# Expert loop of the MoE half: hidden-activation ring deepened to three and moved, down product and row accumulation run one step later

A Trainium2 kernel in raw Bass, reviewed for correctness before it was run.

## The reference

~~~python
import numpy as np
import jax
import jax.numpy as jnp
def _softmax(x, axis=-1):
    return jax.nn.softmax(x, axis=axis)
def _gelu(x):
    return jax.nn.gelu(x, approximate=True)
def _silu(x):
    return jax.nn.silu(x)
def _sigmoid(x):
    return jax.nn.sigmoid(x)
def _layernorm(x, axis=-1, eps=1e-05):
    m = jnp.mean(x, axis=axis, keepdims=True)
    v = jnp.var(x, axis=axis, keepdims=True)
    return (x - m) / jnp.sqrt(v + eps)
def _scatter_add(tgt, idx, src, axis=0):
    return tgt.at[idx].add(src)
def _segment_sum(src, seg, n):
    return jax.ops.segment_sum(src, seg, n)
kernel_name = 'mk_sandwich_d1_jaxref_r8_13f8a5'
def setup_inputs(seed: int=0):
    np.random.seed(seed)
    _w = jnp.asarray
    def _L0_attn_setup():
        import jax, jax.numpy as jnp
        import numpy as np
        HEADS, DIM_HEAD, LANDMARKS, PINV_ITERS = (8, 64, 32, 6)
        WQK_DIM = 32
        CONV_K = 33
        def moore_penrose_pinv(x, iters):
            I = jnp.eye(x.shape[-1], dtype=x.dtype)
            abs_x = jnp.abs(x)
            scale = jnp.max(abs_x.sum(-1)) * jnp.max(abs_x.sum(-2))
            z = jnp.swapaxes(x, -1, -2) / scale
            for _ in range(iters):
                xz = x @ z
                z = 0.25 * z @ (13 * I - xz @ (15 * I - xz @ (7 * I - xz)))
            return z
        def nystrom_attention(x, qkv_w, out_w, out_b, conv_w):
            b, n, d = x.shape
            h, dh, m = (HEADS, DIM_HEAD, LANDMARKS)
            scale = dh ** (-0.5)
            qkv = x @ qkv_w
            q, k, v = jnp.split(qkv, 3, axis=-1)
            split = lambda t: t.reshape(b, n, h, dh).transpose(0, 2, 1, 3)
            q, k, v = (split(q) * scale, split(k), split(v))
            l = n // m
            q_l = q.reshape(b, h, m, l, dh).mean(axis=3)
            k_l = k.reshape(b, h, m, l, dh).mean(axis=3)
            attn1 = jax.nn.softmax(jnp.einsum('bhid,bhjd->bhij', q, k_l), axis=-1)
            attn2 = jax.nn.softmax(jnp.einsum('bhid,bhjd->bhij', q_l, k_l), axis=-1)
            attn3 = jax.nn.softmax(jnp.einsum('bhid,bhjd->bhij', q_l, k), axis=-1)
            attn2_inv = moore_penrose_pinv(attn2, PINV_ITERS)
            out = attn1 @ (attn2_inv @ (attn3 @ v))
            pad = CONV_K // 2
            res = jax.lax.conv_general_dilated(v, conv_w, window_strides=(1, 1), padding=((pad, pad), (0, 0)), dimension_numbers=('NCHW', 'OIHW', 'NCHW'), feature_group_count=h)
            out = out + res
            out = out.transpose(0, 2, 1, 3).reshape(b, n, h * dh)
            return out @ out_w + out_b
        def _reference_tuple_inner(dense, adj_rows, adj_cols, adj_vals, wq, wk, wv_w, wv_b, qkv_w, out_w, out_b, conv_w):
            b, n, d = dense.shape
            xg = nystrom_attention(dense, qkv_w, out_w, out_b, conv_w)
            enc = xg[0] + dense
            q = enc @ wq
            k = enc @ wk
            scores = jnp.einsum('bid,bjd->bij', q, k) / jnp.sqrt(jnp.float32(WQK_DIM))
            data = scores[0]
            contrib = adj_vals * data[adj_rows, adj_cols]
            A_raw = jax.ops.segment_sum(contrib, adj_rows, num_segments=n)
            alpha = jax.nn.softmax(A_raw)
            value = dense @ wv_w + wv_b
            xl = alpha[:, None] * value
            wei = jax.nn.sigmoid(-xl)
            sw = wei * wei
            xo = xl * 2 * sw + 2 * enc * (1 - sw)
            return (xo, A_raw)
        key = jax.random.key(seed)
        ks = jax.random.split(key, 12)
        n, d, E = (1024, 128, 16384)
        inner = HEADS * DIM_HEAD
        s = lambda fan: (1.0 / np.sqrt(fan)).astype(np.float32) if isinstance(fan, np.ndarray) else np.float32(1.0 / np.sqrt(fan))
        return {'dense': jax.random.normal(ks[0], (1, n, d), jnp.float32), 'adj_rows': jax.random.randint(ks[1], (E,), 0, n), 'adj_cols': jax.random.randint(ks[2], (E,), 0, n), 'adj_vals': jax.random.uniform(ks[3], (E,), jnp.float32), 'wq': jax.random.normal(ks[4], (d, WQK_DIM), jnp.float32) * s(d), 'wk': jax.random.normal(ks[5], (d, WQK_DIM), jnp.float32) * s(d), 'wv_w': jax.random.normal(ks[6], (d, d), jnp.float32) * s(d), 'wv_b': jnp.zeros((d,), jnp.float32), 'qkv_w': jax.random.normal(ks[7], (d, 3 * inner), jnp.float32) * s(d), 'out_w': jax.random.normal(ks[8], (inner, d), jnp.float32) * s(inner), 'out_b': jnp.zeros((d,), jnp.float32), 'conv_w': jax.random.normal(ks[9], (HEADS, 1, CONV_K, 1), jnp.float32) * s(CONV_K)}
    _L0_attn_in = _L0_attn_setup()
    def _L0_ffn_setup():
        import jax, jax.numpy as jnp
        import numpy as np
        B, L, D = (4, 64, 128)
        E, TOP_K = (16, 4)
        F = 4 * D
        key = jax.random.key(seed)
        ks = jax.random.split(key, 6)
        scale = 0.02
        return {'x': jax.random.normal(ks[0], (B, L, D), jnp.float32), 'keys': jax.random.normal(ks[1], (E, D), jnp.float32), 'w1': jax.random.normal(ks[2], (E, F, D), jnp.float32) * scale, 'b1': jnp.zeros((E, F), jnp.float32), 'w2': jax.random.normal(ks[3], (E, D, F), jnp.float32) * scale, 'b2': jnp.zeros((E, D), jnp.float32), 'rw': jax.random.normal(ks[4], (E, D), jnp.float32) * scale, 'rb': jnp.zeros((E,), jnp.float32)}
    _L0_ffn_in = _L0_ffn_setup()
    _d = {'L0_attn_dense': _L0_attn_in['dense'], 'L0_attn_adj_rows': _L0_attn_in['adj_rows'], 'L0_attn_adj_cols': _L0_attn_in['adj_cols'], 'L0_attn_adj_vals': _L0_attn_in['adj_vals'], 'L0_attn_wq': _L0_attn_in['wq'], 'L0_attn_wk': _L0_attn_in['wk'], 'L0_attn_wv_w': _L0_attn_in['wv_w'], 'L0_attn_wv_b': _L0_attn_in['wv_b'], 'L0_attn_qkv_w': _L0_attn_in['qkv_w'], 'L0_attn_out_w': _L0_attn_in['out_w'], 'L0_attn_out_b': _L0_attn_in['out_b'], 'L0_attn_conv_w': _L0_attn_in['conv_w'], 'L0_ffn_keys': _L0_ffn_in['keys'], 'L0_ffn_w1': _L0_ffn_in['w1'], 'L0_ffn_b1': _L0_ffn_in['b1'], 'L0_ffn_w2': _L0_ffn_in['w2'], 'L0_ffn_b2': _L0_ffn_in['b2'], 'L0_ffn_rw': _L0_ffn_in['rw'], 'L0_ffn_rb': _L0_ffn_in['rb']}
    _x0 = _d['L0_attn_dense']
    _d['L0_attn_dense'] = jax.random.normal(jax.random.fold_in(jax.random.key(seed), 1), (8, 512, 128), dtype=_x0.dtype)
    del _x0
    return _d
def reference(L0_attn_dense, L0_attn_adj_rows, L0_attn_adj_cols, L0_attn_adj_vals, L0_attn_wq, L0_attn_wk, L0_attn_wv_w, L0_attn_wv_b, L0_attn_qkv_w, L0_attn_out_w, L0_attn_out_b, L0_attn_conv_w, L0_ffn_keys, L0_ffn_w1, L0_ffn_b1, L0_ffn_w2, L0_ffn_b2, L0_ffn_rw, L0_ffn_rb):
    def _L0_attn_ref(dense, adj_rows, adj_cols, adj_vals, wq, wk, wv_w, wv_b, qkv_w, out_w, out_b, conv_w):
        import jax, jax.numpy as jnp
        import numpy as np
        HEADS, DIM_HEAD, LANDMARKS, PINV_ITERS = (8, 64, 32, 6)
        WQK_DIM = 32
        CONV_K = 33
        def moore_penrose_pinv(x, iters):
            I = jnp.eye(x.shape[-1], dtype=x.dtype)
            abs_x = jnp.abs(x)
            scale = jnp.max(abs_x.sum(-1)) * jnp.max(abs_x.sum(-2))
            z = jnp.swapaxes(x, -1, -2) / scale
            for _ in range(iters):
                xz = x @ z
                z = 0.25 * z @ (13 * I - xz @ (15 * I - xz @ (7 * I - xz)))
            return z
        def nystrom_attention(x, qkv_w, out_w, out_b, conv_w):
            b, n, d = x.shape
            h, dh, m = (HEADS, DIM_HEAD, LANDMARKS)
            scale = dh ** (-0.5)
            qkv = x @ qkv_w
            q, k, v = jnp.split(qkv, 3, axis=-1)
            split = lambda t: t.reshape(b, n, h, dh).transpose(0, 2, 1, 3)
            q, k, v = (split(q) * scale, split(k), split(v))
            l = n // m
            q_l = q.reshape(b, h, m, l, dh).mean(axis=3)
            k_l = k.reshape(b, h, m, l, dh).mean(axis=3)
            attn1 = jax.nn.softmax(jnp.einsum('bhid,bhjd->bhij', q, k_l), axis=-1)
            attn2 = jax.nn.softmax(jnp.einsum('bhid,bhjd->bhij', q_l, k_l), axis=-1)
            attn3 = jax.nn.softmax(jnp.einsum('bhid,bhjd->bhij', q_l, k), axis=-1)
            attn2_inv = moore_penrose_pinv(attn2, PINV_ITERS)
            out = attn1 @ (attn2_inv @ (attn3 @ v))
            pad = CONV_K // 2
            res = jax.lax.conv_general_dilated(v, conv_w, window_strides=(1, 1), padding=((pad, pad), (0, 0)), dimension_numbers=('NCHW', 'OIHW', 'NCHW'), feature_group_count=h)
            out = out + res
            out = out.transpose(0, 2, 1, 3).reshape(b, n, h * dh)
            return out @ out_w + out_b
        def _reference_tuple_inner(dense, adj_rows, adj_cols, adj_vals, wq, wk, wv_w, wv_b, qkv_w, out_w, out_b, conv_w):
            b, n, d = dense.shape
            xg = nystrom_attention(dense, qkv_w, out_w, out_b, conv_w)
            enc = xg[0] + dense
            q = enc @ wq
            k = enc @ wk
            scores = jnp.einsum('bid,bjd->bij', q, k) / jnp.sqrt(jnp.float32(WQK_DIM))
            data = scores[0]
            contrib = adj_vals * data[adj_rows, adj_cols]
            A_raw = jax.ops.segment_sum(contrib, adj_rows, num_segments=n)
            alpha = jax.nn.softmax(A_raw)
            value = dense @ wv_w + wv_b
            xl = alpha[:, None] * value
            wei = jax.nn.sigmoid(-xl)
            sw = wei * wei
            xo = xl * 2 * sw + 2 * enc * (1 - sw)
            return (xo, A_raw)
        return _reference_tuple_inner(dense, adj_rows, adj_cols, adj_vals, wq, wk, wv_w, wv_b, qkv_w, out_w, out_b, conv_w)[0]
    def _L0_ffn_ref(x, keys, w1, b1, w2, b2, rw, rb):
        import jax, jax.numpy as jnp
        import numpy as np
        B, L, D = (4, 64, 128)
        E, TOP_K = (16, 4)
        F = 4 * D
        diff = x[:, :, None, :] - keys
        dist2 = jnp.sum(diff * diff, axis=-1)
        logits = -dist2 + jnp.einsum('bld,ed->ble', x, rw) + rb
        topv, topi = jax.lax.top_k(logits, TOP_K)
        w = jax.nn.softmax(topv, axis=-1)
        hidden = jax.nn.gelu(jnp.einsum('bld,efd->blef', x, w1) + b1, approximate=False)
        exp_out = jnp.einsum('blef,edf->bled', hidden, w2) + b2
        sel = jnp.take_along_axis(exp_out, topi[..., None], axis=2)
        fused = jnp.sum(w[..., None] * sel, axis=2)
        return fused
    x = L0_attn_dense
    x = x + _layernorm(_L0_attn_ref(_layernorm(x, axis=-1), L0_attn_adj_rows, L0_attn_adj_cols, L0_attn_adj_vals, L0_attn_wq, L0_attn_wk, L0_attn_wv_w, L0_attn_wv_b, L0_attn_qkv_w, L0_attn_out_w, L0_attn_out_b, L0_attn_conv_w), axis=-1)
    x = x + _layernorm(_L0_ffn_ref(_layernorm(x, axis=-1), L0_ffn_keys, L0_ffn_w1, L0_ffn_b1, L0_ffn_w2, L0_ffn_b2, L0_ffn_rw, L0_ffn_rb), axis=-1)
    return x
_drawn_inputs = setup_inputs
def setup_inputs(seed=0):
    import zlib
    import numpy as np
    out = dict(_drawn_inputs(seed))
    spreads = {'L0_attn_wv_b': (0.0, 0.8),
     'L0_attn_out_b': (0.0, 0.1),
     'L0_ffn_b1': (0.0, 0.1),
     'L0_ffn_b2': (0.0, 0.1),
     'L0_ffn_rb': (0.0, 0.8)}
    factors = {'L0_attn_adj_vals': 3.797,
     'L0_attn_wq': 4.042,
     'L0_attn_wk': 4.391,
     'L0_attn_wv_w': 3.844,
     'L0_ffn_rw': 2.833}
    for name, (base, spread) in spreads.items():
        noise = np.random.default_rng([zlib.crc32(name.encode()), seed]).standard_normal(out[name].shape)
        drawn = base * np.exp(spread * noise) if base else spread * noise
        out[name] = jnp.asarray(drawn.astype(out[name].dtype))
    for name, factor in factors.items():
        out[name] = (out[name] * factor).astype(out[name].dtype)
    return out
~~~

## The kernel before

This version passed the check below.

Parts that the change does not touch are left out, as marked.

~~~python
import concourse.bass as bass
from concourse import mybir
from contextlib import ExitStack
def sandwich_kernel(nc, dense, adj_rows, adj_cols, adj_vals, wq, wk, wv_w, wv_b, qkv_w, wq_t, wk_t, out_w, out_b,
                    conv_pad, keys_t, w1_t, b1_t, w2_t, b2, rw_t, rb, out):
    fp32 = mybir.dt.float32
    bf16 = mybir.dt.bfloat16
    fp16 = mybir.dt.float16
    i32 = mybir.dt.int32
    ALU = mybir.AluOpType
    ACT = mybir.ActivationFunctionType
    AX = mybir.AxisListType
    P = 128
    B, N, D = dense.shape
    NT = N // P
    T = B * NT
    H, DH, L = 8, 64, 32
    LW = N // L
    HG = P // L
    HP = H // 2
    G2 = H // HG
    PINV = 6
    KC = 33
    HALO = KC // 2
    WIN = P + 2 * HALO
    BAND_CUTS = [min(N, H * WIN - c) for c in range(0, H * WIN, N)]
    EDGES = adj_rows.shape[0]
    EC = EDGES // P
    EG = 8
    EACT = 2
    NG = EC // EG
    QK = wq.shape[1]
    NS = 3
    E, TOPK = keys_t.shape[1], 4
    F = w1_t.shape[2]
    FC = F // P
    EPS = 1e-5
    S = 2
    TS = T // S
    JT = TS * TOPK
    NI = JT + E - 1
    JALL, IALL = S * JT, S * NI
    XW = D + 2 * E
    RING = 8
    SLOTS = 32
    LEAD = 3
    BEHIND = 36
    GRP = 4
    XR = 24
    PACE = 12
    XSEM = 12
    WR = 4
    BEHIND_2 = 13
    HB = [4, 2]
    POOL_PRE = NT + 1
    LANES_ACT = TS - 2
    ctx = ExitStack()
    with ctx:
        def sb(name, shape, dt=fp32):
            return ctx.enter_context(nc.sbuf_tensor(name, shape, dt))
        def sem(name):
            return ctx.enter_context(nc.semaphore(name))
# ... lines 63 to 86 left out
        BT = P // E
# ... lines 88 to 107 left out
        EDGE_OC, EDGE_OR = EDGES // 2, EDGES // 2 + NT * EG * P
        WB = F + FC
        shared = sb("shared", [P, max(EDGE_OR + EG * N, E * (WB + FC * D))])
        colb = shared[:, 0:EDGE_OC].bitcast(fp16)
        oh_c = shared[:, EDGE_OC:EDGE_OR].bitcast(bf16).rearrange("p (a c n) -> p a c n", a=2, c=NT)
        oh_r = shared[:, EDGE_OR:EDGE_OR + EG * N].bitcast(bf16).rearrange("p (a j n) -> p a j n", a=2, j=EG)
        EDGE_OR1 = EDGE_OR + EG * N // 2
        qlT, klT = [shared[:, EDGE_OR1 + i * HP * B * L:EDGE_OR1 + (i + 1) * HP * B * L]
                    .rearrange("p (c n) -> p c n", c=HP) for i in range(2)]
        p1 = xnT[:, 2 * N:4 * N].rearrange("p (a j) -> p a j", j=L)
        p3 = xnT[:, 4 * N:6 * N].rearrange("p (g n) -> p g n", g=G2)
        p3T = xnT[:, 6 * N:8 * N].rearrange("p (g t n) -> p g t n", g=G2, t=NT)
        band_up = shared[:, EDGE_OC:EDGE_OC + H * WIN].rearrange("p (h m) -> p h m", h=H)
        outT = shared[:, EDGE_OR1:EDGE_OR1 + NT * N].rearrange("p (c n) -> p c n", c=NT)
        w2_sb = shared[:, E * WB:E * (WB + FC * D)].rearrange("p (e c d) -> p e c d", e=E, c=FC)
        BH = B // S
        XL = 2 * BH * D
        xl = [m[:, a:a + n * XL // 2].rearrange("p (a b d) -> p a b d", a=n, b=BH)
              for m, a, n in ((xnT, 0, 2), (shared, WR * WB, NT))]
        sg = [m[:, a:a + 2 * XL].rearrange("p (a b d) -> p a b d", a=NT, b=BH)
              for m, a in ((xnT, XL), (shared, WR * WB + 2 * XL))]
        TE = TS * E
        att = sb("att", [P, 7, N])
# ... lines 131 to 159 left out
        col_dram = nc.dram_tensor("col_dram", [EDGES], fp16, kind="Internal").ap()
# ... lines 161 to 185 left out
        YW = 2 * D
# ... lines 187 to 198 left out
        iota_p = sb("iota_p", [P, 1])
        blk_cmp = sb("blk_cmp", [P, E])
        blk_exp = sb("blk_exp", [P, 1])
        exp_row = sb("exp_row", [1, 2 * P], i32)
        xd = [nc.dram_tensor(f"xd{h}", [P * TS, XW], fp32, kind="Internal").ap() for h in range(S)]
        yd = nc.dram_tensor("yd", [TOPK * P * T, D], fp32, kind="Internal").ap()
        xT_ring = xnT[:, 0:2 * N].rearrange("p (a n) -> p a n", a=2)
        xrow = xnT[:, 2 * N:2 * N + TS * XW].rearrange("p (t w) -> p t w", w=XW)
        tot, cum = [xnT[:, 7 * N + i * TE:7 * N + (i + 1) * TE].rearrange("p (e t) -> p e t", e=E) for i in range(2)]
        HOT = TOPK * P // 2
        hot_lane, hot_tile, away = [[
            m[:, a:a + n * k * w // 2].bitcast(fp16).rearrange("p (a k n) -> p a k n", a=n, k=k)
            for n, (m, a) in zip(ns, at)] for ns, k, w, at in (
                (HB, TOPK, P, ((early, 0), (xnT, 0))),
                ((TS, HB[1]), TOPK, JT, ((early, 3 * SLOTS * D // 2), (xnT, HB[1] * HOT))),
                (HB, 1, P, ((early, HB[0] * HOT), (xnT, 7 * N))))]
        khots = attf[:, 2 * TE:(2 + TOPK) * TE].rearrange("p (k t e) -> p k t e", k=TOPK, t=TS)
        khot_pos = xnT[:, 0:TOPK * TE].rearrange("p (k t e) -> p k t e", k=TOPK, t=TS)
        scaled = xnT[:, 2 * N:2 * N + TS * D].rearrange("p (t d) -> p t d", d=D)
        part_of = [early[:, 2 * N + k * TE:2 * N + (k + 1) * TE].rearrange("p (t e) -> p t e", t=TS) for k in range(TOPK)]
        xgT = early[:, 0:SLOTS * D].rearrange("p (a d) -> p a d", a=SLOTS)
        yg = early[:, SLOTS * D:2 * SLOTS * D].rearrange("p (a d) -> p a d", a=SLOTS)
        idx_src, idx_dst = [early[:, 2 * SLOTS * D + i * JALL:2 * SLOTS * D + (i + 1) * JALL].bitcast(mybir.dt.uint32)
                            for i in range(2)]
        valf = value[:, :, :].rearrange("p t d -> p (t d)")
        work = [0]
        def of_work(width):
            work[0] += width
            return valf[:, work[0] - width:work[0]]
        xg = shared[:, WR * WB:WR * WB + XR * XW].rearrange("p (a d) -> p a d", a=XR)
        hT = of_work(2 * F).rearrange("p (a f) -> p a f", a=2)
        own_f = of_work(SLOTS * 2 * E)
        own = own_f.rearrange("p (a n) -> p a n", a=SLOTS)
        zero_r = attf[:, 3 * TOPK * YW + TE:3 * TOPK * YW + 2 * TE]
        w1_now = shared[:, 0:WR * WB].rearrange("p (a f) -> p a f", a=WR)
        w1b = nc.dram_tensor("w1b", [P, E, WB], fp32, kind="Internal").ap()
        mask = [attf[:, 3 * TOPK * YW - JT * E // 2:3 * TOPK * YW].bitcast(bf16).rearrange("p (j e) -> p j e", e=E),
                sb("mask_1", [P, JT, E], bf16)]
        gT = pinv_c[:, 2 * WB + JALL:2 * WB + JALL + TE].rearrange("p (q n) -> p q n", n=P)
        YCHUNKS = TS * D // YW
        yk = shared[:, 0:TOPK * TS * D].rearrange("p (k n) -> p k n", k=TOPK)
        YCUTS = [b * NT for b in range(BH + 1)]
        Y_PE = (1, 3)
        khot = [k0, k1, k2, k3]
        topf = idx_f[:, 0, :].rearrange("p (t k) -> p t k", t=T)
        gsum = p1m
        bank = [ctx.enter_context(nc.psum_tensor(f"bank{i}", [P, 512], fp32)) for i in range(8)]
        x_in = [sem(f"x_in{i}") for i in range(4)]
        wv_in, wqkv_in, wt_in, encw_in, band_in = [sem(s) for s in (
            "wv_in", "wqkv_in", "wt_in", "encw_in", "band_in")]
        edge_in, col_moved, ffnc_in = [sem(s) for s in ("edge_in", "col_moved", "ffnc_in")]
        w_in = sem("w_in")
        const_step, const_ready = sem("const_step"), sem("const_ready")
        dve_step, act_step = sem("dve_step"), sem("act_step")
        stat_ready, std_ready, xn_ready, xnT_ps, xnT_ready, val_ps, val_ready, xl_ready = [sem(s) for s in (
            "stat_ready", "std_ready", "xn_ready", "xnT_ps", "xnT_ready", "val_ps", "val_ready", "xl_ready")]
        xl_ps, ql_ps, ql_ready, kl_ps, kl_ready, v_ps, v_ready = [sem(s) for s in (
            "xl_ps", "ql_ps", "ql_ready", "kl_ps", "kl_ready", "v_ps", "v_ready")]
        a2_ps, row_shift, row_exp = [sem(s) for s in ("a2_ps", "row_shift", "row_exp")]
        r_ps, r1_ready, r3_ready, s3_ps, s3_max, p3_ready, p3T_ps, p3T_ready, a3v_ps, a3v_ready = [sem(s) for s in (
            "r_ps", "r1_ready", "r3_ready", "s3_ps", "s3_max", "p3_ready", "p3T_ps", "p3T_ready", "a3v_ps", "a3v_ready")]
# ... lines 260 to 284 left out
        xg_in, y_out = [[sem(f"{s}{i}") for i in range(n)] for s, n in (("xg_in", XSEM), ("y_out", RING))]
        xgT_ps, xgT_ready, up_ps, h_ready, down_ps, y_ready = [sem(s) for s in (
            "xgT_ps", "xgT_ready", "up_ps", "h_ready", "down_ps", "y_ready")]
        w1_in = [sem(f"w1_in{s}") for s in range(WR)]
        yk_in, pool_done = [sem(f"yk_in{i}") for i in range(3 + len(YCUTS) - 1)], sem("pool_done")
        out_ready, out_done = sem("out_ready"), sem("out_done")
        block = ctx.enter_context(nc.Block())
        def tok(t):
            return slice(t * P, (t + 1) * P)
        def loaded(b):
            return min(b, 2 + b // 4)
        def freed(eng, sem, count):
            if count > 0:
                eng.wait_ge(sem, count)
        def step_of(n):
            return n // JT * NI + n % JT
        def tile_at(i):
            return i // NI * JT + min(i % NI, JT - 1)
        def brought(i):
            if i < NI:
                return min(JT, tile_at(i) + 2 + min(i, LEAD)) + min(max(0, i - LIST_STEP - 3), 2 + LEAD)
            return min(JALL, tile_at(i) + 2 + LEAD)
        def hots_of(i):
            j = i - HOT_STEP
            return TS + j // 3 * 2 + j % 3 if 0 <= j < 3 * TS // 2 and j % 3 < 2 else None
        HOT_STEP, LIST_STEP = 44, 69
        def x2T_bank(b):
            return bank[b % 2] if b < BH else bank[5]
        def bias_bank(q):
            return bank[2 + 4 * (q % 2)] if q < 4 else bank[4]
        def expert(eng, i):
            at = i // NI * P + i % NI
            _, e = nc.values_load_multi_w_load_instructions(
                exp_row[0:1, at:at + 1], engines=[eng.engine], min_val=0, max_val=E - 1,
                skip_runtime_bounds_check_because="the row is clamped to 0..E-1 when it is made")
            return e[0]
        def slot_of(i, e):
            return (i // NI * JT + i % NI - e) & (SLOTS - 1)
        def over_b(ap, t):
            return ap[:, :, :].rearrange("p (b t) d -> p t b d", t=NT)[:, t, :, :]
# ... lines 325 to 328 left out
        def yk_at(h, c):
            return (yk_in[c % 3], 16 * (c // 3 + 1)) if h == 0 else (yk_in[3 + c], 16)
        def stored(h):
            return yd.rearrange("(k s p t) d -> s p k (t d)", k=TOPK, s=S, p=P)[h, :, :, :]
        def act_lane(t):
            return t < LANES_ACT or t >= TS
        def act_lanes(t):
            return t + 1 if t < LANES_ACT else LANES_ACT + max(0, t + 1 - TS)
        def of_pair(r, o):
            return r.rearrange("p (c o l) -> p c o l", o=2, l=L)[:, :, o, :]
        def last_sum(t):
            c = t // NT - BH
            if c not in Y_PE:
                return xn[:, t, :]
            return bank[3 if t >= T - NT // 2 else Y_PE.index(c)][:, tok(t % NT)]
        def xnT_of(b):
            return (xnT_odd if b % 2 else xnT_ready, b // 2 + 1)
        def hot_slot(t):
            return t if t < TS else t % HB[1]
        @block.sync
        def _(sp):
# ... lines 350 to 371 left out
            sp.dma_start(w1b[:, :, 0:F], w1_t).then_inc(w_in, 16)
            sp.dma_start(w1b[:, :, F:WB], b1_t).then_inc(w_in, 16)
            sp.wait_ge(colT_ready, 1)
            sp.dma_start(col_dram.rearrange("(c e) -> c e", e=P), colT[:, :]).then_inc(col_moved, 16)
# ... lines 376 to 381 left out
            sp.wait_ge(alpha_ps, 1)
            sp.dma_start(w2_sb, w2_t).then_inc(w_in, 16)
            def store_rows(h):
                sp.wait_ge(xn_ready, B + (h + 1) * BH)
# ... lines 386 to 392 left out
            def first_weights(i):
                e = expert(sp, i)
                freed(sp, h_ready, i - WR + 1)
                sp.dma_start(w1_now[:, i % WR, :], w1b[:, bass.ds(e, 1), :].rearrange("p a f -> p (a f)"))\
                  .then_inc(w1_in[i % WR], 16)
            def finish(i):
                j = i - NI - 16
# ... lines 400 to 428 left out
        def _(pool):
# ... lines 430 to 506 left out
            def rows(n):
                if n >= PACE:
                    pool.wait_ge(xgT_ps, n - PACE + 1)
                if n >= XR:
                    pool.wait_ge(own_ready, 3 * ((n - XR) // GRP) + 1)
                if n >= XSEM:
                    pool.wait_ge(xg_in[n % XSEM], 16 * (n // XSEM))
# ... lines 514 to 516 left out
            def results(m):
# ... lines 518 to 520 left out
                pool.indirect_dma_start(out=yd[:, :],
                                        out_offset=bass.IndirectOffsetOnAxis(ap=idx_dst[:, m:m + 1], axis=0),
                                        in_=yg[:, m % SLOTS, :], in_offset=None).then_inc(y_out[m % RING], 16)
            pool.wait_ge(pool_done, POOL_PRE)
            pool.wait_ge(idx_ready, 1)
# ... lines 526 to 545 left out
        def _(act):
# ... lines 547 to 647 left out
            def row_distances(pair, s, used=True):
                if used:
                    act.wait_ge(ohr_act, 4 * pair + 2 * s)
                for a in range(EACT):
                    ins = act.activation(row_away[:, a, :], iota_r[:, :], ACT.Abs, scale=-1.0,
                                         bias=idx_f[:, 0, bass.ds((2 * pair + s) * EG + EG - EACT + a, 1)])
                ins.then_inc(ohr_act, 1)
            def last_rows(pair, s):
# ... lines 656 to 707 left out
            def hot_lanes(t):
                h, s = t // TS, t % HB[t // TS]
                freed(act, hot_used, t - HB[h] + 1)
                step(act.activation(away[h][:, s, 0, :], iota_r[:, 0:P], ACT.Abs, scale=-1.0,
                                    bias=lane[:, t % TS, TOPK - 1:TOPK]))
# ... lines 713 to 732 left out
            part_std(0, 2, 0)
            act.wait_ge(norm_ready, B + 1)
            for t in range(TS):
                row(t, t // NT)
            gate_exp(0)
            target_parts()
            act.wait_ge(sorted_ready, 2)
            for t in range(LANES_ACT):
                hot_lanes(t)
            gT_copy(0)
            for q in range(BH):
                bias_copy(q)
            table(2, ACT.Gelu)
            def prepare(i):
                if i in (15, 17, 19, 21):
                    x2T_copy(BH + (i - 15) // 2)
                if i == 30:
                    gate_exp(1)
                elif i == HOT_STEP:
                    act.wait_ge(sorted_ready, 5)
                if hots_of(i):
                    hot_lanes(hots_of(i))
            def finish(i):
                j = i - NI
                if j == 2:
                    gT_copy(1)
                elif j in (5, 7, 9, 11):
                    bias_copy(4 + (j - 5) // 2)
            def gelu(i):
                act.wait_ge(up_ps, i + 1)
                freed(act, down_ps, i - 1)
                for c in range(FC):
                    ins = act.activation(hT[:, i % 2, tok(c)], bank[2 + i % 2][:, tok(c)], ACT.Gelu,
                                         bias=w1_now[:, i % WR, F + c:F + c + 1])
                ins.then_inc(h_ready, 1)
            def xT_copy(n):
                act.wait_ge(xgT_ps, n + 1)
                if n >= SLOTS:
                    act.wait_ge(up_ps, step_of(n - SLOTS) + E)
                act.activation(xgT[:, n % SLOTS, :], bank[n % 2][:, 0:P], ACT.Copy).then_inc(xgT_ready, 1)
            act.wait_ge(xd_done, 16)
            for n in range(brought(0)):
                xT_copy(n)
            for i in range(IALL):
                gelu(i)
                for n in range(brought(i), brought(i + 1)):
                    xT_copy(n)
                if i < NI:
                    prepare(i)
                else:
                    finish(i)
            def last_std(c):
                act.wait_ge(stat_ready, B + 6 + c)
                act.activation(std[:, (BH + c) * NT:(BH + c + 1) * NT], mv[:, (BH + c) * NT:(BH + c + 1) * NT, 1],
                               ACT.Sqrt, bias=eps_c[:, 0:1]).then_inc(std_ready, 1)
            def last_norms(c):
                act.wait_ge(norm_ready, B + 4 + c)
                for t in range((BH + c) * NT if c < BH - 1 else T - NT // 2, (BH + c + 1) * NT):
                    ins = act.activation(xn[:, t, :], last_sum(t), ACT.Identity, bias=nmr[:, t:t + 1],
                                         scale=rstd[:, t:t + 1])
                ins.then_inc(value_sum, 1)
            table(1, ACT.Sqrt)
            for c in range(BH):
# ... lines 796 to 798 left out
        def _(dve):
            steps = [0]
            v = nc.vector
            def step(ins):
                steps[0] += 1
                ins.then_inc(dve_step, 1)
                dve.wait_ge(dve_step, steps[0])
            def row_stats(src, t, last):
                for i in t:
                    ins = v.bn_stats(stats[:, i, :], src[:, i, :])
                step(ins)
                for i in t:
                    ins = v.bn_aggr(mv[:, i, :], stats[:, i, :])
                ins.then_inc(last, 1)
            def batch(b):
                return range(b * NT, (b + 1) * NT)
# ... lines 815 to 832 left out
            for n, c in enumerate((7.0, 15.0)):
                ins = v.tensor_scalar(identw[:, n, :, :], ident_c[:, :].unsqueeze(1).broadcast_to([P, G2, L]), c, None,
                                      ALU.mult)
            ins.then_inc(xT_ready, 1)
# ... lines 837 to 870 left out
            for c in range(2):
                dve.wait_ge(kl_ps, c + 1)
                v.tensor_scalar(klT[:, 2 * c:2 * c + 2, :].rearrange("p c n -> p (c n)"), bank[6 + c][:, :],
                                1.0 / LW, None, ALU.mult).then_inc(kl_ready, 1)
            def shift_max(ps, dst, mx, out_sem):
                step(v.tensor_reduce(out=mx, in_=ps, axis=AX.X, op=ALU.max))
# ... lines 877 to 885 left out
            for o in range(2):
                ins = v.tensor_scalar(of_pair(r1, o), bank[6 + o][:, 0:HP * L].rearrange("p (c l) -> p c l", l=L),
                                      DH ** -0.5, None, ALU.mult)
            ins.then_inc(r1_ready, 1)
            values(6)
# ... lines 891 to 908 left out
            step(v.reciprocal(sinv[:, 2:3], sinv[:, 2:3]))
            v.tensor_scalar(z[:, :, :], xT[:, :, :], sinv[:, 2:3], None, ALU.mult).then_inc(z_ready, 1)
            v.tensor_scalar(zT[:, :, :], a2[:, 0:G2, :], sinv[:, 2:3], None, ALU.mult).then_inc(zT_ready, 1)
            p3_max(1)
            def p1_max(h):
# ... lines 914 to 1073 left out
            step(v.reciprocal(asc[0:1, 2:3], asc[0:1, 1:2]))
            v.tensor_scalar(arow[:, :], arow[:, :], asc[0:1, 2:3], None, ALU.mult).then_inc(arow_ready, 1)
            dve.wait_ge(alpha_ps, 3)
            v.tensor_scalar(nalpha[:, :], bank[6][:, 0:NT], -1.0, None, ALU.mult).then_inc(alpha_ready, 1)
            v.tensor_copy(alpha[:, :], bank[6][:, 0:NT]).then_inc(alpha_ready, 1)
            dve.wait_ge(alpha_ready, 2)
# ... lines 1080 to 1084 left out
            def gated(t):
# ... lines 1086 to 1091 left out
                v.tensor_tensor(out=over_part(xn, t, 0), in0=over_part(xn, t, 0), in1=xl[0][:, t % 2, :, :],
                                op=ALU.add).then_inc(gated_done, 1)
            def some_stats(src, t0, t1, last):
                for t in range(t0, t1):
                    ins = v.bn_stats(stats[:, t, :], src[:, t, :])
# ... lines 1097 to 1310 left out
            experts_of(0)
            def normal(to, of, t, last):
                ins = v.tensor_scalar(to, of, rstd[:, t:t + 1], nmr[:, t:t + 1], ALU.mult, ALU.add)
                if t % NT == NT - 1:
                    ins.then_inc(last, 1)
            def prepare(i):
                if 25 <= i < 25 + TS:
# ... lines 1318 to 1386 left out
            def finish(i):
                j = i - NI - 18
                if 31 <= j < 31 + TS:
                    normal(xn[:, j - 31, :], xn[:, j - 31, :], j - 31, value_sum)
                if 0 <= j < 3 * YCHUNKS:
                    c = j // 3
                    two = xn[:, 2 * c:2 * c + 2, :]
                    if j % 3 < 2:
# ... lines 1395 to 1402 left out
                        if j % 3 == 1:
                            ins.then_inc(yk_used, 1)
                            dve.wait_ge(yk_used, c + 1)
                    else:
                        some_stats(xn, 2 * c, 2 * c + 2, c == YCHUNKS - 1)
                elif 26 <= j <= 28:
# ... lines 1409 to 1423 left out
                 .then_inc(out_ready, 1)
            def bring(g):
                n, h = g * GRP, g * GRP // JT
                s, r, j = n % SLOTS, n % XR, n % JT
                dve.wait_ge(xgT_ps, n + GRP)
                v.tensor_tensor(out=own[:, s:s + GRP, :].rearrange("p j (a e) -> p j a e", a=2),
                                in0=xg[:, r:r + GRP, D:XW].rearrange("p j (a e) -> p j a e", a=2),
                                in1=mask[h][:, j:j + GRP, :].unsqueeze(2).broadcast_to([P, GRP, 2, E]),
                                op=ALU.mult).then_inc(own_ready, 1)
                if n >= SLOTS:
                    for m in range(n, n + GRP):
                        dve.wait_ge(y_out[m % RING], 16 * ((m - SLOTS) // RING + 1))
                v.memset(yg[:, s:s + GRP, :], 0.0).then_inc(own_ready, 1)
                dve.wait_ge(own_ready, 3 * g + 1)
                v.tensor_reduce(out=idx_dst[:, n:n + GRP], in_=own[:, s:s + GRP, E:2 * E], axis=AX.X, op=ALU.max)\
                 .then_inc(own_ready, 1)
            def y_add(i, e):
                at = slot_of(i, e)
                dve.wait_ge(down_ps, i + 1)
                dve.wait_ge(own_ready, 3 * (tile_at(i) // GRP + 1))
                freed(dve, y_ready, i)
                y = yg[:, bass.ds(at, 1), :].rearrange("p a d -> p (a d)")
                v.scalar_tensor_tensor(out=y, in0=bank[6 + i % 2][:, 0:P],
                                       scalar=own_f[:, bass.ds(at * (2 * E) + e, 1)],
                                       in1=y, op0=ALU.mult, op1=ALU.add).then_inc(y_ready, 1)
            dve.wait_ge(xd_done, 16)
            dve.wait_ge(exp_ready, 1)
            for g in range(brought(0) // GRP):
                bring(g)
            for i in range(IALL):
                if i - 2 == NI:
                    dve.wait_ge(exp_ready, 2)
                e = expert(dve, i - 2) if i >= 2 else None
                for g in range(brought(i) // GRP, brought(i + 1) // GRP):
                    bring(g)
                if i >= 2:
                    y_add(i - 2, e)
                if i < NI:
                    prepare(i)
                else:
                    finish(i)
            for i in (IALL - 2, IALL - 1):
                y_add(i, expert(dve, i))
            def last_adds(c, t0, t1):
                dve.wait_ge(*yk_at(1, c))
                for k in range(TOPK):
                    step(v.tensor_tensor(out=xn[:, TS + t0:TS + t1, :], in0=xn[:, TS + t0:TS + t1, :],
                                         in1=yk[:, k, t0 * D:t1 * D].rearrange("p (t d) -> p t d", d=D), op=ALU.add))
            def last_stats(c):
                for t in batch(BH + c):
                    ins = v.bn_stats(stats[:, t, :], last_sum(t))
                step(ins)
                for t in batch(BH + c):
                    ins = v.bn_aggr(mv[:, t, :], stats[:, t, :])
                ins.then_inc(stat_ready, 1)
            def last_shift(c):
                sl = slice((BH + c) * NT, (BH + c + 1) * NT)
                dve.wait_ge(std_ready, B + 3 + c)
                step(norm(sl))
                v.tensor_tensor(out=nmr[:, sl], in0=nmr[:, sl], in1=shift[:, sl], op=ALU.subtract)\
                 .then_inc(norm_ready, 1)
            dve.wait_ge(gT_ready, 10)
            last_adds(0, 0, NT)
            last_stats(0)
            last_adds(2, 2 * NT, 3 * NT)
            last_shift(0)
            dve.wait_ge(val_ps, B + 1)
            last_stats(1)
            last_stats(2)
            last_shift(1)
            add_up(BH)
            last_shift(2)
# ... lines 1496 to 1506 left out
        def _(pe):
# ... lines 1508 to 1516 left out
            def band_product(c):
                w = BAND_CUTS[c]
                pe.wait_ge(band_in, 16)
                if c < 2:
                    pe.wait_ge(val_ready, B - 1 + c)
                else:
                    pe.wait_ge(band_ready, 1)
                mm(bank[2 + c % 2][:, 0:w], flip[:, :], band_up[:, :, :].rearrange("p h m -> p (h m)")[:, c * N:c * N + w],
                   start=True, stop=True).then_inc(band_ps, 1)
            def value_product(b):
# ... lines 1527 to 1531 left out
                for t in range(NT):
                    ins = mm(bank[2 + b % 2][:, tok(t)], xnT[:, tok(b * NT + t)], wv_sb[:, :], start=True, stop=True)
                ins.then_inc(val_ps, 1)
            for b in range(B):
                pe.wait_ge(xn_ready, b + 1)
                if b >= 2:
                    pe.wait_ge(*xnT_of(b - 2))
                transposes(lambda t: bank[b % 2][:, tok(t)], lambda t: xn[:, b * NT + t, :], NT).then_inc(xnT_ps, 1)
                for t in range(NT):
                    at = b * L + t * (P // LW)
# ... lines 1542 to 1546 left out
            def v_product(t):
                if t < 2:
                    pe.wait_ge(band_ready, t + 2)
                else:
                    pe.wait_ge(v_ready, t - 1)
                mm(bank[3 - t % 2][:, :], xnT[:, tok(t)], wqkv_sb[:, 2 * H * DH:3 * H * DH], start=True, stop=True)\
                    .then_inc(v_ps, 1)
            pe.wait_ge(wqkv_in, 16)
# ... lines 1555 to 1568 left out
            nc.tensor.transpose(bank[1][:, 0:P], idx_f[:, 1, :], ident[:, :]).then_inc(colT_ps, 1)
            def head(ap, h, cols=slice(None)):
                return ap[h % 2 * DH:(h % 2 + 1) * DH, h // 2, cols]
            pe.wait_ge(ql_ready, 2)
# ... lines 1573 to 1629 left out
            def p3_T(g):
                pe.wait_ge(outT_ready, g + 1)
                transposes(lambda t: bank[4 + g][:, tok(t)], lambda t: p3[:, g, tok(t)], NT).then_inc(p3T_ps, 1)
            def p1_T(g):
                if g == 0:
# ... lines 1635 to 1730 left out
            pe.wait_ge(enc0_ready, 1)
            transposes(lambda t: bank[1][:, tok(t)], lambda t: xn[:, t, :], NT).then_inc(encT_k_q_ps, 1)
            pe.wait_ge(encT_ready, 1)
            for t in range(NT):
# ... lines 1735 to 1753 left out
            def segment(pair, s):
# ... lines 1755 to 1757 left out
                for j in range(EG):
                    for c in range(NT):
                        ins = mm(bank[4][:, c * NS * QK:(c + 1) * NS * QK], oh_r[:, s, j, tok(c)],
                                 kvs[:, s, j, :, :].rearrange("p n q -> p (n q)"), start=False, stop=False,
                                 skip_group_check=True)
# ... lines 1763 to 1776 left out
            for t in range(NT):
                ins = mm(bank[5][0:1, tok(t)], araw[:, t:t + 1], ident[:, :], start=True, stop=True)
            ins.then_inc(alpha_ps, 1)
            idle(6, 7)
            pe.wait_ge(arow_ready, 3)
            for t in range(NT):
                ins = mm(bank[6][:, t:t + 1], arow[0:1, tok(t)], ones[0:1, 0:1], start=True, stop=True)
            ins.then_inc(alpha_ps, 1)
            pe.wait_ge(comb_ready, 1)
            mm(bank[5][:, 0:E], ones[:, :], ksq[:, :], start=True, stop=True)
            mm(bank[5][:, E:2 * E], ones[:, :], comb[:, :], start=True, stop=True).then_inc(ksq_ps, 1)
            def x2_T(b):
                pe.wait_ge(x2_ready, b + 1)
                if b > BH:
                    pe.wait_ge(xnT_ready, B // 2 + b)
                transposes(lambda t: x2T_bank(b)[:, tok(t)], lambda t: x[:, b * NT + t, :], NT).then_inc(xnT_ps, 1)
            def router(b):
                if b == 0:
                    pe.wait_ge(comb_ready, 2)
                pe.wait_ge(xnT_ready, B // 2 + b + 1)
                for t in range(NT):
                    at = (b % BH * NT + t) * E
                    ins = mm(bank[4][:, at:at + E], xT_ring[:, b % 2, tok(t)], comb[:, :], start=True, stop=True)
                if b % BH == BH - 1:
                    ins.then_inc(logit_ps, 1)
# ... lines 1802 to 1806 left out
            def table(t):
                h, s = t // TS, t % HB[t // TS]
                if act_lane(t):
                    pe.wait_ge(hot_lane_ready, act_lanes(t))
                pe.wait_ge(hot_ready, t + 1 + t // NT + 1 if h == 0 else TS + TS // NT + 2 * (t - TS + 1))
                for k in range(TOPK):
                    ins = mm(bank[5][:, 0:JT], hot_lane[h][:, s, k, :], hot_tile[h][:, hot_slot(t), k, :],
# ... lines 1814 to 1823 left out
            def bias_rows(q):
                pe.wait_ge(gT_ready, max(q, 1) if q < 4 else q + 2)
                mm(bias_bank(q)[:, :], gT[:, q % 4 // 2, :], b2_bd[:, (q % 2) * 512:(q % 2 + 1) * 512],
                   start=True, stop=True).then_inc(gT_ps, 1)
# ... lines 1828 to 1848 left out
                elif i == 22:
                    router(B - 1)
                elif i == 35:
                    prefix(1)
                elif i == HOT_STEP + 16:
                    step_experts(1)
                if hots_of(i - 1):
                    table(hots_of(i - 1))
            def finish(i):
                j = i - NI
                if j == 1:
                    gates_T(1)
                elif j in (4, 6, 8, 10):
                    bias_rows(4 + (j - 4) // 2)
            def rows_T(n):
                pe.wait_ge(xg_in[n % XSEM], 16 * (n // XSEM + 1))
                freed(pe, xgT_ready, n - 1)
                nc.tensor.transpose(bank[n % 2][:, 0:P], xg[:, n % XR, 0:D], ident[:, :]).then_inc(xgT_ps, 1)
            def up(i, e):
                pe.wait_ge(xgT_ready, tile_at(i) + 1)
                pe.wait_ge(w1_in[i % WR], 16 * (i // WR + 1))
                freed(pe, h_ready, i - 1)
                x_now = xgT[:, bass.ds(slot_of(i, e), 1), :].rearrange("p a d -> p (a d)")
                for c in range(FC):
                    ins = mm(bank[2 + i % 2][:, tok(c)], w1_now[:, i % WR, tok(c)], x_now, start=True, stop=True)
                ins.then_inc(up_ps, 1)
            def down(i, e):
                pe.wait_ge(h_ready, i + 1)
                freed(pe, y_ready, i - 1)
                for c in range(FC):
                    ins = mm(bank[6 + i % 2][:, 0:D], hT[:, i % 2, tok(c)], w2_sb[:, bass.ds(e, 1), c, :]
                             .rearrange("p a d -> p (a d)"), start=(c == 0), stop=(c == FC - 1))
                ins.then_inc(down_ps, 1)
            pe.wait_ge(exp_ready, 1)
            pe.wait_ge(w_in, 48)
            for n in range(brought(0)):
                rows_T(n)
            pe.wait_ge(gT_ready, 5)
            before, e, after_e = None, None, expert(pe, 0)
            for i in range(IALL):
                before, e = e, after_e
                up(i, e)
                if i + 1 == NI:
                    pe.wait_ge(exp_ready, 2)
                if i + 1 < IALL:
                    after_e = expert(pe, i + 1)
                for n in range(brought(i), brought(i + 1)):
                    rows_T(n)
                if i >= 1:
                    down(i - 1, before)
                if i < NI:
                    prepare(i)
                else:
                    finish(i)
            down(IALL - 1, e)
            def last_sums(c, t0, t1):
                at = t0 % NT * P
                some = bank[3 if t1 == TS else Y_PE.index(c)][:, at:at + (t1 - t0) * P]
                mm(some, ident[:, :], xn[:, TS + t0:TS + t1, :].rearrange("p t d -> p (t d)"), start=True, stop=False)
                pe.wait_ge(*yk_at(1, c))
                for k in range(TOPK):
                    ins = mm(some, ident[:, :], yk[:, k, t0 * D:t1 * D], start=False, stop=(k == TOPK - 1))
                ins.then_inc(val_ps, 1)
            idle(34, 2)
            pe.wait_ge(*yk_at(1, 0))
            idle(8, 2)
            pe.wait_ge(gT_ready, 10)
            last_sums(1, NT, 2 * NT)
            last_sums(3, 3 * NT, 3 * NT + NT // 2)
            last_sums(3, 3 * NT + NT // 2, TS)
def kernel(**inputs):
    import numpy as np
    import concourse.bacc as bacc
    from concourse.bass_utils import run_bass_kernel_spmd
    a = {k.split("_", 2)[2]: np.asarray(v) for k, v in inputs.items()}
    E, F, D = a["w1"].shape
    P, DH = 128, 64
    H = a["qkv_w"].shape[1] // (3 * DH)
    taps = a["conv_w"].reshape(H, -1)
    K = taps.shape[1]
    conv_pad = np.zeros((H, 2 * P - 2 + K), taps.dtype)
    conv_pad[:, P - 1:P - 1 + K] = taps[:, ::-1]
    def heads(w):
        return w.reshape(D, H, DH).transpose(2, 1, 0)
    arrays = dict(
# ... lines 1934 to 1940 left out
    args = {k: nc.dram_tensor(f"in_{k}", v.shape, mybir.dt.from_np(v.dtype), kind="ExternalInput").ap()
            for k, v in arrays.items()}
    args["out"] = nc.dram_tensor("out_x", a["dense"].shape, mybir.dt.float32, kind="ExternalOutput").ap()
# ... lines 1944 to 1947 left out
~~~

## The change

The expert loop should stop holding TensorE on the Gelu of the step just issued. The hidden activations get a ring of `HR = 3` slots in the free columns of `shared` behind `xg`. The down product of a step is issued two steps after its up product, and VectorE's accumulation three steps after. The waits, the expert values carried on TensorE and the tails after the loop are shifted to match.

~~~diff
--- before.py
+++ after.py
@@ -225,9 +225,10 @@
         def of_work(width):
             work[0] += width
             return valf[:, work[0] - width:work[0]]
         xg = shared[:, WR * WB:WR * WB + XR * XW].rearrange("p (a d) -> p a d", a=XR)
-        hT = of_work(2 * F).rearrange("p (a f) -> p a f", a=2)
+        HR = 3
+        hT = shared[:, WR * WB + XR * XW:WR * WB + XR * XW + HR * F].rearrange("p (a f) -> p a f", a=HR)
         own_f = of_work(SLOTS * 2 * E)
         own = own_f.rearrange("p (a n) -> p a n", a=SLOTS)
         zero_r = attf[:, 3 * TOPK * YW + TE:3 * TOPK * YW + 2 * TE]
         w1_now = shared[:, 0:WR * WB].rearrange("p (a f) -> p a f", a=WR)
@@ -759,11 +760,11 @@
                 elif j in (5, 7, 9, 11):
                     bias_copy(4 + (j - 5) // 2)
             def gelu(i):
                 act.wait_ge(up_ps, i + 1)
-                freed(act, down_ps, i - 1)
+                freed(act, down_ps, i - HR + 1)
                 for c in range(FC):
-                    ins = act.activation(hT[:, i % 2, tok(c)], bank[2 + i % 2][:, tok(c)], ACT.Gelu,
+                    ins = act.activation(hT[:, i % HR, tok(c)], bank[2 + i % 2][:, tok(c)], ACT.Gelu,
                                          bias=w1_now[:, i % WR, F + c:F + c + 1])
                 ins.then_inc(h_ready, 1)
             def xT_copy(n):
                 act.wait_ge(xgT_ps, n + 1)
@@ -1450,20 +1451,20 @@
             dve.wait_ge(exp_ready, 1)
             for g in range(brought(0) // GRP):
                 bring(g)
             for i in range(IALL):
-                if i - 2 == NI:
+                if i - 3 == NI:
                     dve.wait_ge(exp_ready, 2)
-                e = expert(dve, i - 2) if i >= 2 else None
+                e = expert(dve, i - 3) if i >= 3 else None
                 for g in range(brought(i) // GRP, brought(i + 1) // GRP):
                     bring(g)
-                if i >= 2:
-                    y_add(i - 2, e)
+                if i >= 3:
+                    y_add(i - 3, e)
                 if i < NI:
                     prepare(i)
                 else:
                     finish(i)
-            for i in (IALL - 2, IALL - 1):
+            for i in range(IALL - 3, IALL):
                 y_add(i, expert(dve, i))
             def last_adds(c, t0, t1):
                 dve.wait_ge(*yk_at(1, c))
                 for k in range(TOPK):
@@ -1875,32 +1876,33 @@
             def down(i, e):
                 pe.wait_ge(h_ready, i + 1)
                 freed(pe, y_ready, i - 1)
                 for c in range(FC):
-                    ins = mm(bank[6 + i % 2][:, 0:D], hT[:, i % 2, tok(c)], w2_sb[:, bass.ds(e, 1), c, :]
+                    ins = mm(bank[6 + i % 2][:, 0:D], hT[:, i % HR, tok(c)], w2_sb[:, bass.ds(e, 1), c, :]
                              .rearrange("p a d -> p (a d)"), start=(c == 0), stop=(c == FC - 1))
                 ins.then_inc(down_ps, 1)
             pe.wait_ge(exp_ready, 1)
             pe.wait_ge(w_in, 48)
             for n in range(brought(0)):
                 rows_T(n)
             pe.wait_ge(gT_ready, 5)
-            before, e, after_e = None, None, expert(pe, 0)
+            before, last, e, after_e = None, None, None, expert(pe, 0)
             for i in range(IALL):
-                before, e = e, after_e
+                before, last, e = last, e, after_e
                 up(i, e)
                 if i + 1 == NI:
                     pe.wait_ge(exp_ready, 2)
                 if i + 1 < IALL:
                     after_e = expert(pe, i + 1)
                 for n in range(brought(i), brought(i + 1)):
                     rows_T(n)
-                if i >= 1:
-                    down(i - 1, before)
+                if i >= 2:
+                    down(i - 2, before)
                 if i < NI:
                     prepare(i)
                 else:
                     finish(i)
+            down(IALL - 2, last)
             down(IALL - 1, e)
             def last_sums(c, t0, t1):
                 at = t0 % NT * P
                 some = bank[3 if t1 == TS else Y_PE.index(c)][:, at:at + (t1 - t0) * P]
~~~

## The check

The check is the build for the chip, then a run in the instruction-level simulator with its race detector on. The run must end, and the outputs must be finite and agree with the reference within bounds. The ways it can end:

A. it passes
B. a data race: two accesses to the same memory (SBUF, PSUM or DRAM) that nothing orders, a PSUM bank conflict among them
C. a semaphore race: a wait that different increments can meet, or an increment or clear that is not ordered with a wait and can change what the wait sees
D. deadlock or hang: instructions wait on each other for ever, whether the build finds the cycle, the simulator stops, or the run times out
E. NaN or inf turns up in an output or on the way
F. wrong values: finite, but they differ from the reference by more than the check allows
G. a read of memory that was never written or still holds another tile's data, or an access out of bounds
H. the build refuses the kernel: no space, an operand or instruction that the hardware rules do not allow, or a check of the builder such as low-precision accumulation
I. the chip stops the program with an error

## The review, before the run

Constants: F=512, WB=516, XR·XW=24·160=3840, JT=64, NI=79, IALL=158.

**New place of `hT` (highest risk).** It occupies `shared` columns 2064+3840=5904 to 7440.
- `w1_now` ends at 2064, `xg` at 5904, and `w2_sb` starts at 8256, so none of them overlaps it.
- `sg[1]` covers 4112..6160 and overlaps 5904..6160. The first write is `gelu(0)`, behind `up_ps`, `xgT_ready`, `xgT_ps`, `xg_in` and the row gathers. Those gathers are issued after `pool.wait_ge(pool_done, POOL_PRE)`. `xg` already reuses nearly all of `xl[1]` and `sg[1]` on that same order.
- `colb` (0..8192) was last read in the edge phase, which the whole chain follows.
- `yk` (0..8192) overlaps `hT`. Its half-1 loads need every scattered row. The last row belongs to step 157, so its scatter should follow `y_ready` 158, `down_ps` 158 and hence every read of `hT`. The wait inside `results` is not shown, but `w1_now` and `xg` already depended on it.
- An alias defined in omitted lines and live during the loop is the one thing that cannot be closed.

**`own_f` moves to `valf[0:1024]`.** `hT` used to live there. The first write in `bring` follows `xgT_ps`, hence the same Pool wait, so the gating reads of `value` are over. Nothing else shown draws from `of_work`.

**Ring and bank counts.**
- `gelu(i)` overwrites the slot of step i-3 and waits for `down_ps` ≥ i-2, which is down(i-3). Exact.
- `up(i)` reuses bank 2+i%2 after `h_ready` ≥ i-1, which is gelu(i-2). Exact.
- `down(i)` reuses bank 6+i%2 after `y_ready` ≥ i-1, which is y_add(i-2). Exact.
- The `w1_now` slot still waits for gelu(i-4), which itself follows up(i-4).
- In half 0 an accumulation in iteration i touches rows no older than i-18. In half 0 `bring` there replaces rows up to about i-27, so `own` and `yg` keep their margin there.

**Expert values.** On TensorE at i=2, `before` is expert 0, `last` is 1 and `e` is 2, so `down(i - 2, before)` matches. After i=157, `last` is 156 and `e` is 157, matching the two tail calls. VectorE covers 0..154 in the loop and 155..157 after it. Both give 158 increments. The `exp_ready` wait at `i - 3 == NI` precedes the first load of half 1.

**Deadlock.**
- TensorE iteration i needs y_add(i-4), from VectorE iteration i-1. Before, it needed y_add(i-3), from the same iteration.
- VectorE iteration i needs down(i-3), from TensorE iteration i-1. That distance is unchanged too.
- ScalarE's need of down(i-3) also lies in TensorE iteration i-1, as before. TensorE's need of Gelu becomes looser.
- Only consumers of `y_ready` move by one. A half-0 row r is complete at VectorE iteration r+18.
- Row 63 is complete at iteration 81. SyncE first wants half 0 around step 95, VectorE at 97.
- A `yg` slot refilled near iteration i needs y_add up to about i-12, and i-4 is done.
- The Pool order between gathers and scatters is not shown. With `BEHIND_2` = 13 read as a lag in rows, a scatter after row 64 needs VectorE iteration 69, and row 65 is needed at TensorE step 73.

**Weaker implied order.** TensorE and VectorE now know one Gelu less at each iteration. The side work shown has its own waits: `xnT_ready`, `hot_lane_ready`, `gT_ready`, `hot_used`.

**Numerics and shapes.** Same fp32 operands and the same order of additions per row. `hT` is written before it is read. Four expert values are live on TensorE instead of three.

Least trusted: the claim that `shared[5904:7440]` is free throughout the loop.

A 0.86, B 0.06, C 0.01, D 0.03, E 0.005, F 0.02, G 0.005, H 0.01, I 0.00

Forecast: A.

## The result

The version passed the check. It also gave the right result on a Trainium2 chip.

## An earlier try

An earlier version of this change failed with a data race:

~~~text
RaceCondition: Single-core race (core 0)
WRITE(shared) without proper synchronization with prior op READ(shared) which is PE instruction #2804, but this WRITE is only synchronized with PE instructions through #2803.
Prior Instruction I-12620 :  PE Matmult wait:S[xgT_ready]>=1 out=[dt.float32@bank0_set:[[512, 128], [1, 128]]] in=[dt.float32@ident_set:[[128, 128], [1, 128]], dt.float32@shared_set+2384:[[16448, 128], [1, 128]]] start_tensor_calc=True stop_tensor_calc=True is_transpose=True tile_size=(128, 128) tile_position=(0, 0)  update:S[xgT_ps]++1
Current Instruction I-3400 : ACT Activation out=[dt.float32@shared_set+2320:[[16448, 128], [1, 128]]] in=[dt.float32@bank2_set+256:[[512, 128], [1, 128]], dt.float32@shared_set+514:[[16448, 128], [1, 1]], 1, 0] func=ActivationFunctionType.Gelu 
~~~

From that version to this one:

~~~diff
--- before.py
+++ after.py
@@ -221,19 +221,19 @@
         idx_src, idx_dst = [early[:, 2 * SLOTS * D + i * JALL:2 * SLOTS * D + (i + 1) * JALL].bitcast(mybir.dt.uint32)
                             for i in range(2)]
         valf = value[:, :, :].rearrange("p t d -> p (t d)")
         work = [0]
         def of_work(width):
             work[0] += width
             return valf[:, work[0] - width:work[0]]
         xg = shared[:, WR * WB:WR * WB + XR * XW].rearrange("p (a d) -> p a d", a=XR)
         HR = 3
-        hT = shared[:, WR * WB:WR * WB + HR * F].rearrange("p (a f) -> p a f", a=HR)
+        hT = shared[:, WR * WB + XR * XW:WR * WB + XR * XW + HR * F].rearrange("p (a f) -> p a f", a=HR)
         own_f = of_work(SLOTS * 2 * E)
         own = own_f.rearrange("p (a n) -> p a n", a=SLOTS)
         zero_r = attf[:, 3 * TOPK * YW + TE:3 * TOPK * YW + 2 * TE]
         w1_now = shared[:, 0:WR * WB].rearrange("p (a f) -> p a f", a=WR)
         w1b = nc.dram_tensor("w1b", [P, E, WB], fp32, kind="Internal").ap()
         mask = [attf[:, 3 * TOPK * YW - JT * E // 2:3 * TOPK * YW].bitcast(bf16).rearrange("p (j e) -> p j e", e=E),
                 sb("mask_1", [P, JT, E], bf16)]
         gT = pinv_c[:, 2 * WB + JALL:2 * WB + JALL + TE].rearrange("p (q n) -> p q n", n=P)
         YCHUNKS = TS * D // YW
~~~

## Which parts matter

Each of these was run through the same check:

- the change without its part at lines 763 to 765 (from `freed(act, down_ps, i - 1)`) of the kernel before: failed with a data race ("RaceCondition: Single-core race (core 0) / READ(shared) without proper synchronization with prior op WRITE(shared) which is Activation instruction #272, but this READ is only synchronized with Activation instructions through #271. / Prior Instruction I-3435 : ACT Activation wait:S[down_ps]>=3 out=[dt.float32@shared_set+5904:[[16448, 128], [1, 128]]] in=[dt.float32@bank2_set:[[512, 128], [1, 128]], dt.float32@shared_set+512:[[16448, 128], [1, 1]], 1, 0] func=ActivationFunctionType.Gelu ")
- the change without its part at lines 1454 to 1465 (from `if i - 2 == NI:`) of the kernel before: passed the check

## Why

**The place of `hT` in `shared`.** This is the riskiest point, and the earlier try bears that out. There `hT` began at `WR * WB` = 2064, inside `xg`, which covers 2064 to 5904. The reported write is `shared_set+2320`, which is slot 0, chunk 2. The reported read is `shared_set+2384` = 2064 + 2·160, which is `xg` slot 2.

The trip can be counted out. `brought(0)` is 2 and `brought(1)` is 4, so TensorE issues `rows_T(0)` and `rows_T(1)`, then `up(0)`, then `rows_T(2)`. The transpose in the report waits for `xgT_ready` ≥ 1, and `freed(pe, xgT_ready, n - 1)` gives that value at n = 2. The Gelu of step 0 waits only for `up(0)`. The transpose right after it (#2804, against "only synchronized with PE instructions through #2803") was therefore free to read row 2 while ScalarE wrote over it.

The only difference from that try to this version is the offset `WR * WB + XR * XW`. It puts `hT` at 5904 to 7440, exactly behind `xg` and below `w2_sb` at 16·516 = 8256. The row width of 16448 in the tool text agrees with these sizes. The second failing run also shows slot 0 at `shared_set+5904`.

**Writer and reader must use the same slot.** ScalarE writes `hT[:, i % HR, tok(c)]` and `down` reads `hT[:, i % HR, tok(c)]`. The run without the ScalarE part left the writer at `i % 2`.
- Its report names a Gelu waiting for `down_ps` ≥ 3. The old `freed(act, down_ps, i - 1)` gives that at i = 4, whose slot is 4 % 2 = 0.
- `down(3)` reads slot 3 % 3 = 0 and waits for four Gelus only. It is therefore unordered with step 4's first write, as #272 against #271 says.
- The reading instruction is not printed; `down(3)` follows from this count.

That removed part held both the index and the wait count, but the index explains the failure. The old count with `i % HR` would only be stricter (not run).

**The count `i - HR + 1`.** It asks for `down(i-3)`, the last reader of the slot. That product also stands before `up(i)` in TensorE's queue. The Trainium skill's TensorE page says matmuls complete in program order, so `act.wait_ge(up_ps, i + 1)` seems to cover it already. Whether the kernel passes without the `down_ps` wait was not run.

**PSUM.**
- `freed(pe, y_ready, i - 1)` keeps `down(i)` off bank 6+i%2 until `y_add(i-2)` has read it.
- `freed(pe, h_ready, i - 1)` keeps `up(i)` off bank 2+i%2 until Gelu i-2 has read it.
- Neither line changed, because the ring of banks is still two deep. Loosening either count by one would leave a read and a write of one bank unordered (not run).

**Expert values.** `before, last, e = last, e, after_e` makes `before` the expert of step i-2, and the tail calls use `last` and `e` for steps 156 and 157. Keeping the old two-value shift would have multiplied by the next step's `w2`. No semaphore would show that, only wrong values (not run).

**VectorE's extra step.** The run without it passed. `y_add` waits for its own product with `dve.wait_ge(down_ps, i + 1)`, and as far as this run shows the lag from two to three is not needed for correctness. Both forms make 158 increments of `y_ready`.

**Not settled.** No timing is shown, so nothing says the change is faster. Any Pool waits on `y_ready` and any further aliases of 5904 to 7440 lie in omitted lines. For the inputs that were run, the pass vouches for them.

## On a chip

The version also gave the right result on a Trainium2 chip; a simulator pass alone would have left open how the engines overlap in real time. The Trainium skill's page on PSUM says that two engines on one bank and quadrant at once raise an error and can return wrong data. Between an up product and its Gelu, and between a down product and its `y_add`, the code rules that out by the `up_ps`, `h_ready`, `down_ps` and `y_ready` waits, which do not depend on the expert values. The runs themselves cover the expert orders that the inputs produced.

## The review in hindsight

The forecast was right. The deciding step was the interval count: "`w1_now` ends at 2064, `xg` at 5904, and `w2_sb` starts at 8256, so none of them overlaps it." The earlier try failed on exactly that point, and the place named as least trusted, "`shared[5904:7440]` is free throughout the loop", is the buffer it misplaced.

The ring, bank and expert counts hold. The review rightly called the wait for down(i-3) "Exact"; it did not note that `down(i-3)` already precedes `up(i)` in TensorE's queue, so `up_ps` seems to imply it. It also did not separate the parts needed for correctness from VectorE's extra step of lag, which the second run shows can be left out. Neither point changes the result.

## What to carry to other kernels

When a buffer is moved into a shared region, write out the column interval of every alias that is live in the same loop, and compare them in numbers before looking at any semaphore; then check the order against the aliases used before and after the loop. Here one missing term in an offset was the earlier try's whole fault. When a ring is deepened, change the slot index in the writer and the reader together; an index left at the old depth on one side showed up here as a data race. A consumer that waits for its own producer's count may not have to move when the producer is delayed, as the run with VectorE's old lag shows; check then that nothing the delayed producer needs stands behind that wait in the consumer's queue.
